# Emission order of the deferred softmax-denominator step and the context step in the fused AdaLN, attention and FFN schedule

A Trainium2 kernel in raw Bass, reviewed for correctness before it was run.

## The reference

~~~python
import numpy as np
import jax
import jax.numpy as jnp
def _softmax(x, axis=-1):
    return jax.nn.softmax(x, axis=axis)
def _gelu(x):
    return jax.nn.gelu(x, approximate=True)
def _silu(x):
    return jax.nn.silu(x)
def _sigmoid(x):
    return jax.nn.sigmoid(x)
def _layernorm(x, axis=-1, eps=1e-05):
    m = jnp.mean(x, axis=axis, keepdims=True)
    v = jnp.var(x, axis=axis, keepdims=True)
    return (x - m) / jnp.sqrt(v + eps)
def _scatter_add(tgt, idx, src, axis=0):
    return tgt.at[idx].add(src)
def _segment_sum(src, seg, n):
    return jax.ops.segment_sum(src, seg, n)
kernel_name = 'mk_adaln_attn_ffn_d1_seqx_r4_7d7228'
def setup_inputs(seed: int=0):
    np.random.seed(seed)
    _w = jnp.asarray
    def _rec_inputs():
        import jax
        import jax.numpy as jnp
        _rk = jax.random.key(seed)
        x = -0.000125 + 0.9999 * jax.random.normal(jax.random.fold_in(_rk, 1), (4, 512, 256), jnp.float32)
        _lenS = 512 - jax.random.randint(jax.random.fold_in(_rk, 7), (4,), 0, max(1, 512 // 4) + 1, jnp.int32)
        _lenS2 = 512 - jax.random.randint(jax.random.fold_in(_rk, 8), (4,), 0, max(1, 512 // 4) + 1, jnp.int32)
        cond_512 = 0.0061147 + 1.02565 * jax.random.normal(jax.random.fold_in(_rk, 11), (4, 128), jnp.float32)
        return (x, cond_512)
    x, cond_512 = _rec_inputs()
    def _L0_cond_setup():
        import jax, jax.numpy as jnp
        import numpy as np
        B, S, D, H, C = (8, 1024, 256, 64, 128)
        INIT_RANGE = 0.01
        key = jax.random.key(seed)
        ks = jax.random.split(key, 6)
        return {'hidden_states': jax.random.normal(ks[0], (B, S, D), dtype=jnp.float32), 'conditions': jax.random.normal(ks[1], (B, C), dtype=jnp.float32), 'down_project': jax.random.normal(ks[2], (D, H), dtype=jnp.float32) * INIT_RANGE, 'down_gamma': jax.random.normal(ks[3], (C, H), dtype=jnp.float32), 'down_beta': jnp.zeros((C, H), dtype=jnp.float32), 'up_project': jax.random.normal(ks[4], (H, D), dtype=jnp.float32) * INIT_RANGE, 'up_gamma': jax.random.normal(ks[5], (C, D), dtype=jnp.float32), 'up_beta': jnp.zeros((C, D), dtype=jnp.float32)}
    _L0_cond_all = _L0_cond_setup()
    _L0_cond_in = {k: v for k, v in _L0_cond_all.items() if k in ('down_project', 'down_gamma', 'down_beta', 'up_project', 'up_gamma', 'up_beta')}
    del _L0_cond_all
    def _L0_attn_setup():
        import jax, jax.numpy as jnp
        import numpy as np
        B, T, D_MODEL = (2, 256, 256)
        H, DEPTH = (8, 5)
        DH = D_MODEL // H
        key = jax.random.key(seed)
        k_x, k_wp, k_bp, k_wv, k_wo = jax.random.split(key, 5)
        x = jax.random.normal(k_x, (B, T, D_MODEL), dtype=jnp.float32)
        Wp = jax.random.normal(k_wp, (D_MODEL, H * DEPTH), dtype=jnp.float32) * 0.02
        bp = jnp.zeros((H * DEPTH,), dtype=jnp.float32)
        Wv = jax.random.normal(k_wv, (D_MODEL, D_MODEL), dtype=jnp.float32) * 0.02
        Wo = jax.random.normal(k_wo, (D_MODEL, D_MODEL), dtype=jnp.float32) * 0.02
        return {'x': x, 'Wp': Wp, 'bp': bp, 'Wv': Wv, 'Wo': Wo}
    _L0_attn_all = _L0_attn_setup()
    _L0_attn_in = {k: v for k, v in _L0_attn_all.items() if k in ('Wp', 'bp', 'Wv', 'Wo')}
    del _L0_attn_all
    def _L0_cond2_setup():
        import jax, jax.numpy as jnp
        import numpy as np
        IN_DIM = 256
        OUT_DIM = 256
        MU_DIM = 128
        K = 30
        key = jax.random.key(seed)
        k1, k2, k3, k4, k5 = jax.random.split(key, 5)
        B, S = (16, 512)
        x = jax.random.normal(k1, (B, S, IN_DIM), dtype=jnp.float32)
        mu = jax.random.normal(k2, (B, MU_DIM), dtype=jnp.float32)
        W_dec = jax.random.normal(k3, (MU_DIM, (IN_DIM + 1) * K), dtype=jnp.float32) / np.sqrt(MU_DIM)
        b_dec = jax.random.normal(k4, ((IN_DIM + 1) * K,), dtype=jnp.float32) * 0.01
        V = jax.random.normal(k5, (K, OUT_DIM), dtype=jnp.float32) / np.sqrt(K)
        return {'x': x, 'mu': mu, 'W_dec': W_dec, 'b_dec': b_dec, 'V': V}
    _L0_cond2_all = _L0_cond2_setup()
    _L0_cond2_in = {k: v for k, v in _L0_cond2_all.items() if k in ('W_dec', 'b_dec', 'V')}
    del _L0_cond2_all
    def _L0_ffn_setup():
        import jax, jax.numpy as jnp
        import numpy as np
        B, S, H, E = (2, 2048, 256, 8)
        SCALE = 0.5
        key = jax.random.key(seed)
        k1, k2 = jax.random.split(key)
        x = jax.random.normal(k1, (B, S, H), dtype=jnp.float32)
        gate_w = jax.random.normal(k2, (E, H), dtype=jnp.float32) * 0.02
        coeff = SCALE * (1.0 + 0.05 * jnp.arange(E, dtype=jnp.float32))
        expert_w = coeff[:, None, None] * jnp.eye(H, dtype=jnp.float32)
        return {'x': x, 'gate_w': gate_w, 'expert_w': expert_w}
    _L0_ffn_all = _L0_ffn_setup()
    _L0_ffn_in = {k: v for k, v in _L0_ffn_all.items() if k in ('gate_w', 'expert_w')}
    del _L0_ffn_all
    return {'x': x, 'cond_512': cond_512, 'L0_cond_down_project': _L0_cond_in['down_project'], 'L0_cond_down_gamma': _L0_cond_in['down_gamma'], 'L0_cond_down_beta': _L0_cond_in['down_beta'], 'L0_cond_up_project': _L0_cond_in['up_project'], 'L0_cond_up_gamma': _L0_cond_in['up_gamma'], 'L0_cond_up_beta': _L0_cond_in['up_beta'], 'L0_attn_Wp': _L0_attn_in['Wp'], 'L0_attn_bp': _L0_attn_in['bp'], 'L0_attn_Wv': _L0_attn_in['Wv'], 'L0_attn_Wo': _L0_attn_in['Wo'], 'L0_cond2_W_dec': _L0_cond2_in['W_dec'], 'L0_cond2_b_dec': _L0_cond2_in['b_dec'], 'L0_cond2_V': _L0_cond2_in['V'], 'L0_ffn_gate_w': _L0_ffn_in['gate_w'], 'L0_ffn_expert_w': _L0_ffn_in['expert_w']}
def reference(x, cond_512, L0_cond_down_project, L0_cond_down_gamma, L0_cond_down_beta, L0_cond_up_project, L0_cond_up_gamma, L0_cond_up_beta, L0_attn_Wp, L0_attn_bp, L0_attn_Wv, L0_attn_Wo, L0_cond2_W_dec, L0_cond2_b_dec, L0_cond2_V, L0_ffn_gate_w, L0_ffn_expert_w):
    import jax
    import jax.numpy as jnp
    def _L0_cond_ref(hidden_states, conditions, down_project, down_gamma, down_beta, up_project, up_gamma, up_beta):
        import jax, jax.numpy as jnp
        import numpy as np
        B, S, D, H, C = (8, 1024, 256, 64, 128)
        INIT_RANGE = 0.01
        dg = conditions @ down_gamma
        db = conditions @ down_beta
        ug = conditions @ up_gamma
        ub = conditions @ up_beta
        w_down = down_project[None, :, :] * dg[:, None, :] + db[:, None, :]
        down = jnp.einsum('bsd,bdh->bsh', hidden_states, w_down)
        act = jax.nn.relu(down)
        w_up = up_project[None, :, :] * ug[:, None, :] + ub[:, None, :]
        up = jnp.einsum('bsh,bhd->bsd', act, w_up)
        return up + hidden_states
    def _L0_attn_ref(x, Wp, bp, Wv, Wo):
        import jax, jax.numpy as jnp
        import numpy as np
        B, T, D_MODEL = (2, 256, 256)
        H, DEPTH = (8, 5)
        DH = D_MODEL // H
        Bx, Tx, d = x.shape
        paths = jax.nn.sigmoid(x @ Wp + bp)
        paths = paths.reshape(Bx, Tx, H, DEPTH).transpose(0, 2, 1, 3)
        pq = paths[:, :, :, None, :]
        pk = paths[:, :, None, :, :]
        agree = pq * pk + (1.0 - pq) * (1.0 - pk)
        sim = jnp.cumprod(agree, axis=-1).sum(axis=-1) / DEPTH
        mask = jnp.triu(jnp.ones((Tx, Tx), dtype=bool), k=1)
        sim = jnp.where(mask[None, None], -jnp.inf, sim)
        attn = jax.nn.softmax(sim, axis=-1)
        V = (x @ Wv).reshape(Bx, Tx, H, DH).transpose(0, 2, 1, 3)
        ctx = jnp.einsum('bhqk,bhkd->bhqd', attn, V)
        ctx = ctx.transpose(0, 2, 1, 3).reshape(Bx, Tx, d)
        return ctx @ Wo
    def _L0_cond2_ref(x, mu, W_dec, b_dec, V):
        import jax, jax.numpy as jnp
        import numpy as np
        IN_DIM = 256
        OUT_DIM = 256
        MU_DIM = 128
        K = 30
        B = mu.shape[0]
        U = (mu @ W_dec + b_dec).reshape(B, IN_DIM + 1, K)
        param = jnp.einsum('bik,kj->bij', U, V)
        weight = param[:, :-1, :]
        bias = param[:, -1, :]
        out = jnp.einsum('bsd,bde->bse', x, weight)
        out = out + bias[:, None, :]
        return out
    def _L0_ffn_ref(x, gate_w, expert_w):
        import jax, jax.numpy as jnp
        import numpy as np
        B, S, H, E = (2, 2048, 256, 8)
        SCALE = 0.5
        scores = jnp.einsum('bsh,eh->bse', x, gate_w)
        chosen = jnp.argmax(scores, axis=-1)
        onehot = jax.nn.one_hot(chosen, gate_w.shape[0], dtype=x.dtype)
        expert_out = jnp.einsum('bsh,efh->bsef', x, expert_w)
        return x + jnp.einsum('bsef,bse->bsf', expert_out, onehot)
    x = x + _L0_attn_ref(_L0_cond_ref(x, cond_512, L0_cond_down_project, L0_cond_down_gamma, L0_cond_down_beta, L0_cond_up_project, L0_cond_up_gamma, L0_cond_up_beta), L0_attn_Wp, L0_attn_bp, L0_attn_Wv, L0_attn_Wo)
    x = x + _L0_ffn_ref(_L0_cond2_ref(x, cond_512, L0_cond2_W_dec, L0_cond2_b_dec, L0_cond2_V), L0_ffn_gate_w, L0_ffn_expert_w)
    return x
_drawn_inputs = setup_inputs
def setup_inputs(seed=0):
    import zlib
    import numpy as np
    out = dict(_drawn_inputs(seed))
    spreads = {'L0_cond_down_beta': (0.0, 0.1), 'L0_cond_up_beta': (0.0, 0.1), 'L0_attn_bp': (0.0, 0.8)}
    factors = {'L0_cond_down_project': 8.0,
     'L0_cond_down_gamma': 8.0,
     'L0_cond_up_project': 3.507,
     'L0_cond_up_gamma': 3.316,
     'L0_attn_Wp': 4.167,
     'L0_cond2_b_dec': 5.494,
     'L0_ffn_gate_w': 3.769}
    for name, (base, spread) in spreads.items():
        noise = np.random.default_rng([zlib.crc32(name.encode()), seed]).standard_normal(out[name].shape)
        drawn = base * np.exp(spread * noise) if base else spread * noise
        out[name] = jnp.asarray(drawn.astype(out[name].dtype))
    for name, factor in factors.items():
        out[name] = (out[name] * factor).astype(out[name].dtype)
    return out
~~~

## The kernel before

This version deadlocked:

~~~text
DeadlockException: Deadlock detected!
simulate(): machine quiescent with 55 timeline(s) still parked — deadlock:
  core 0 I-1220: parked on DeviceAcquire { device: Engine { engine: PE, component: WAIT_STAGE }, role: OTHER, parts: DeviceParts { mask: 65535, mode: 0 } }
  core 0 I-1220: parked on SemWait { wait: SyncWait { sync_type: semaphore, id: 132, ant_name: Some("ctx_ready"), wait_mode: sem_ge_imm, wait_value: Some(4), wait_reg: None }, receive_overhead_ns: 29 }
  core 0 I-1221: parked on DeviceAcquire { device: Engine { engine: PE, component: WAIT_STAGE }, role: OTHER, parts: DeviceParts { mask: 65535, mode: 0 } }
  core 0 I-1222: parked on DeviceAcquire { device: Engine { engine: PE, component: WAIT_STAGE }, role: OTHER, parts: DeviceParts { mask: 65535, mode: 0 } }
  core 0 I-1223: parked on DeviceAcquire { device: Engine { engine: PE, component: WAIT_STAGE }, role: OTHER, parts: DeviceParts { mask: 65535, mode: 0 } }
  core 0 I-1224: parked on DeviceAcquire { device: Engine { engine: PE, component: WAIT_STAGE }, role: OTHER, parts: DeviceParts { mask: 65535, mode: 0 } }
  core 0 I-1225: parked on DeviceAcquire { device: Engine { engine: PE, component: WAIT_STAGE }, role: OTHER, parts: DeviceParts { mask: 65535, mode: 0 } }
  core 0 I-1226: parked on DeviceAcquire { device: Engine { engine: PE, component: WAIT_STAGE }, role: OTHER, parts: DeviceParts { mask: 65535, mode: 0 } }
[cut]
~~~

~~~python
from contextlib import ExitStack
import concourse.bass as bass
from concourse import mybir
F32 = mybir.dt.float32
ALU = mybir.AluOpType
ACT = mybir.ActivationFunctionType
AX_X = mybir.AxisListType.X
P = 128
B, T, D = 4, 512, 256
TT = T // P
DC = D // P
HD = 64
H, DEPTH = 8, 5
DH = D // H
NF = 2 ** DEPTH
HG = 4
NG = H // HG
K = 30
KP = 32
E = 8
CW = 2 * P
U_COLS = D * K // 4
U_PIECE = U_COLS // 4
ROWS = 2 * CW
WARM = 8
PAIRS = [(g, 0, ((0, 0, 256), (1, 128, 128)), True, True, True) for g in range(NG)]
for _g in range(NG):
    PAIRS += [(_g, 1, ((0, 256, 256), (1, 256, 256)), False, True, False),
              (_g, 1, ((2, 256, 256), (3, 384, 128)), True, False, True)]
BP = len(PAIRS)
ALL = B * BP
BC = 2 * NG
def pair(p):
    return p // BP, PAIRS[p % BP]
def chunk(p):
    return sum(pair(i)[1][5] for i in range(p))
def width(p):
    return sum(n for _, _, n in pair(p)[1][2])
def masks(p):
    return sum(pair(i)[1][3] for i in range(p + 1))
def adding(p):
    return pair(p)[1][1] == 1 and p < ALL - 1
def adds(p):
    return sum((1 if pair(i)[1][4] else 2) for i in range(p + 1) if adding(i))
def closes(p):
    return pair(p)[1][1] == 1 and pair(p)[1][5] and p < ALL - 1
def closings(p):
    return sum(closes(i) for i in range(p + 1))
ALL_T, FIRST, SECOND = (0, 1, 2, 3), (0, 1), (2, 3)
def part(b, ts):
    return 1 if ts == FIRST else b + 2
def features(b, ts):
    return [("bias", b, ts), ("tanh", b, ts), ("feat", b, ts)]
PROLOGUE = [("gdn", (0,)), ("gup", 0), ("down", 0), ("gdn", (1, 2, 3)), ("up", 0, 0), ("up", 0, 1), ("gup", 1),
            ("VL", 0, 0), ("VL", 0, 1), *features(0, FIRST), ("VL", 0, 2), ("VL", 0, 3), ("bias", 0, SECOND),
            ("phi", 0, 0, FIRST), ("phi", 0, 1, FIRST), ("tanh", 0, SECOND), ("scores", 0), ("feat", 0, SECOND),
            ("down", 1)]
EARLY_BANK = {("gdn", (0,)): 0, ("gup", 0): 1, ("down", 0): 2, ("gdn", (1, 2, 3)): 3, ("up", 0, 0): 4, ("up", 0, 1): 5,
              ("gup", 1): 0, ("VL", 0, 0): 1, ("VL", 0, 1): 2, ("VL", 0, 2): 4, ("VL", 0, 3): 5,
              ("phi", 0, 0, FIRST): 1, ("phi", 0, 1, FIRST): 2}
def after_scores(b):
    n1, prv = b + 1, b - 1
    gaps = [[] for _ in range(BP)]
    if n1 < B:
        gaps[0] += [("up", n1, 0), ("up", n1, 1)]
        gaps[4] += [("phi", n1, 0, ALL_T), ("phi", n1, 1, ALL_T)]
    if b == 0:
        gaps[0] = [("phi", b, 0, SECOND), ("phi", b, 1, SECOND)] + gaps[0]
        gaps[1] += [("U", 0)]
        gaps[2] += [("VL", n1, 2), ("VL", n1, 3)] + features(n1, ALL_T)
        gaps[3] += [("U", 2)]
        gaps[5] += [("gup", 3), ("Uadd",)]
    elif n1 < B:
        gaps[1] += [("VL", n1, 0), ("VL", n1, 1)]
        gaps[2] += [("zs", prv, ALL_T), ("zo", prv, 0), ("zo", prv, 1), ("VL", n1, 2), ("VL", n1, 3)]
    else:
        gaps[2] += [("zs", prv, ALL_T), ("zo", prv, 0), ("zo", prv, 1)]
        gaps[4] += [("zs", b, FIRST), ("zo", b, 0)]
    if prv >= 0 and n1 < B:
        gaps[5] += [("out", prv, 1)]
    return gaps
def after_context(b):
    n1, n2, prv = b + 1, b + 2, b - 1
    gaps = [[] for _ in range(BP)]
    if b == 0:
        gaps[0] += [("gup", n2)]
        gaps[1] += [("VL", n1, 0), ("VL", n1, 1)]
        gaps[2] += [("U", 1)]
        gaps[3] += [("Q",), ("U", 3)]
        gaps[4] += [("G", 0), ("ubT",)]
        gaps[5] += [("G", 1), ("down", n2), ("WoU",)]
    else:
        gaps[1] += [("zT", prv, ALL_T)]
        gaps[3] += [("zoT", prv, 0), ("zoT", prv, 1)]
        gaps[4] += [("out", prv, 0)]
        gaps[5] += [("out", prv, 2)]
    if b >= 1 and n1 < B:
        gaps[2] += features(n1, ALL_T)
    if prv >= 1:
        gaps[0] += [("out", prv - 1, 3)]
    if b >= 1 and n2 < B:
        gaps[5] += [("down", n2)]
    if b == B - 1:
        gaps[2] += [("zT", b, FIRST)]
        gaps[5] = [("zoT", b, 0), ("out", prv, 1), ("out", prv, 2), ("out", prv, 3)]
    return gaps
ORDER = list(PROLOGUE)
for _b in range(B):
    for _i, (_a, _c) in enumerate(zip(after_scores(_b), after_context(_b))):
        _p = _b * BP + _i
        if _p + 1 < ALL:
            ORDER += [("scores", _p + 1)]
        ORDER += _a + [("context", _p)]
        if _p and closes(_p - 1):
            ORDER += [("den", _p - 1)]
        ORDER += _c
        if _p + 1 < ALL and adding(_p + 1):
            ORDER += [("add", _p + 1)]
ORDER += [("zT", B - 1, SECOND), ("out", B - 1, 0), ("zs", B - 1, SECOND), ("zo", B - 1, 1),
          ("out", B - 1, 1), ("zoT", B - 1, 1), ("out", B - 1, 2), ("out", B - 1, 3)]
NO_BANK = ("scores", "context", "den", "add", "bias", "tanh", "feat", "Uadd", "zo")
EARLY = 6
WORK, _turns, _late = {}, [0] * EARLY, 0
for _n, _s in enumerate(s for s in ORDER if s[0] not in NO_BANK):
    if _s in EARLY_BANK:
        _k = EARLY_BANK[_s]
    else:
        _k, _late = 1 - _late % 2, _late + 1
    WORK[_s] = (_n, _k, _turns[_k])
    _turns[_k] += 1
EARLY_TURNS = [sum(k == i for k in EARLY_BANK.values()) for i in range(EARLY)]
def build(nc, x_tr, first, lift, vl, mix, bp, W_dec, b_dec, expert_tr, out_tr):
    with ExitStack() as ctx:
        def sb(name, shape, dt=F32):
            return ctx.enter_context(nc.sbuf_tensor(name, shape, dt))
        def ps(name, shape, dt=F32):
            return ctx.enter_context(nc.psum_tensor(name, shape, dt))
        def sem(name):
            return ctx.enter_context(nc.semaphore(name))
        first_sb = sb("first_sb", [P, KP + 2 * HD + DC * HD])
        cond_c = first_sb[:, 0:KP]
        gam_dn = first_sb[:, KP:KP + 2 * HD]
        dproj = first_sb[:, KP + 2 * HD:].rearrange("p (c h) -> p c h", c=DC)
        lift_sb = sb("lift_sb", [P, 3 * D])
        gam_up = lift_sb[:, 0:2 * D]
        uproj = lift_sb[:, 2 * D:3 * D]
        w_vl = sb("w_vl", [P, DC, D + H * DEPTH])
        mix_sb = sb("mix_sb", [P, 2 * DC * D + D + DC * P + DC * E])
        wo = mix_sb[:, 0:DC * D].rearrange("p (c n) -> p c n", c=DC)
        wo_t = mix_sb[:, DC * D:2 * DC * D].rearrange("p (c n) -> p c n", c=DC)
        v4 = mix_sb[:, 2 * DC * D:2 * DC * D + D]
        wt = mix_sb[:, 2 * DC * D + D:]
        bp_b = sb("bp_b", [P, H * DEPTH])
        wdec = sb("wdec", [P, (D + 1) * K])
        bdec = sb("bdec", [P, DC, K])
        bdec_row = sb("bdec_row", [B, K])
        ex_t = sb("ex_t", [P, E, DC, D])
        ident = sb("ident", [P, P])
        level = sb("level", [P, HG, NF])
        level_d = sb("level_d", [P, HG * NF])
        rootc = sb("rootc", [P, 1])
        ones = sb("ones", [P, DH])
        rank8 = sb("rank8", [P, TT, E])
        cond_b = sb("cond_b", [P, B, P])
        w_dn = sb("w_dn", [P, B, DC, HD])
        w_up = sb("w_up", [P, B, D])
        u_row = sb("u_row", [P, U_COLS + K])
        u_raw = sb("u_raw", [P, DC, B, K])
        u_w = sb("u_w", [P, DC, B, KP])
        ub_row = sb("ub_row", [B, TT, KP])
        ub_col = sb("ub_col", [P, B])
        wo_u = sb("wo_u", [P, DC, B * KP])
        q_bd = sb("q_bd", [P, TT, E])
        tiles = sb("tiles", [P, 2, HG, CW])
        gexp = sb("gexp", [P, 2, D])
        x_t = sb("x_t", [P, B, DC, T])
        act_t = sb("act_t", [P, T // 2])
        h_t = sb("h_t", [P, DC, T])
        v_sb = sb("v_sb", [P, 2, TT, D + H * DEPTH])
        logit = sb("logit", [P, TT, H * DEPTH])
        sign = sb("sign", [P, TT * H, DEPTH])
        feat = sb("feat", [P, TT * H, NF])
        phi_t = sb("phi_t", [P, 2, NG, T])
        prob = sb("prob", [P, 2, HG, ROWS])
        rden = sb("rden", [P, CW])
        ctx_t = sb("ctx_t", [P, 2, NG, T])
        z_t = sb("z_t", [P, P])
        z_nat = sb("z_nat", [P, TT, KP])
        smax = sb("smax", [P, TT])
        kmax = sb("kmax", [P, TT])
        hit = sb("hit", [P, TT, E])
        key = sb("key", [P, TT, E])
        pick = sb("pick", [P, TT, E])
        zo = sb("zo", [P, TT, E, KP])
        zo_t = sb("zo_t", [P, 2, T])
        u_dram = nc.dram_tensor("u_scratch", (B, D * K), F32, kind="Internal").ap()
        s_ps = ps("s_ps", [P, HG, ROWS])
        c_ps = [ps(f"c_ps{i}", [P, 2 * CW]) for i in range(2)]
        work = [ps(f"work{i}", [P, T]) for i in range(2)]
        work += [s_ps[:, h, :] for h in range(HG)]
        ld_first, ld_lift, ld_vl, ld_bp, ld_mix, ld_wdec, ld_bdec, ld_ex = [
            sem("ld_" + n) for n in ("first", "lift", "vl", "bp", "mix", "wdec", "bdec", "ex")]
        ld_x = [sem(f"ld_x{b}") for b in range(B)]
        ident_ready = sem("ident_ready")
        consts = sem("consts")
        wide_ready = sem("wide_ready")
        rootc_ready = sem("rootc_ready")
        filled = sem("filled")
        emptied = [sem(f"emptied{i}") for i in range(EARLY)]
        logit_ready = sem("logit_ready")
        sign_ready = sem("sign_ready")
        feat_ready = sem("feat_ready")
        scored = sem("scored")
        exped = sem("exped")
        masked = sem("masked")
        summed = sem("summed")
        added = sem("added")
        closed = sem("closed")
        ctx_ready = sem("ctx_ready")
        u_stored = sem("u_stored")
        u_moved = sem("u_moved")
        u_ready = sem("u_ready")
        zo_ready = sem("zo_ready")
        chain_v = sem("chain_v")
        chain_p = sem("chain_p")
        stored = sem("stored")
        def full(eng, step):
            eng.wait_ge(filled, WORK[step][0] + 1)
        def done(eng, step):
            eng.wait_ge(emptied[WORK[step][1]], WORK[step][2] + 1)
        def bank(step):
            return work[WORK[step][1]]
        def empty(step):
            return emptied[WORK[step][1]]
        block = ctx.enter_context(nc.Block())
        @block.sync
        def _(sp):
            sp.dma_start(first_sb[:], first).then_inc(ld_first, 16)
            sp.dma_start(x_t[:, 0, 0], x_tr[0, 0:P]).then_inc(ld_x[0], 16)
            sp.dma_start(w_vl[:], vl.rearrange("p (c n) -> p c n", c=DC)).then_inc(ld_vl, 16)
            sp.dma_start(wdec[0:P // 2], W_dec[0:P // 2]).then_inc(ld_wdec, 16)
            sp.dma_start(mix_sb[:], mix).then_inc(ld_mix, 16)
            sp.dma_start(x_t[:, 2], x_tr[2].rearrange("(c p) t -> p c t", p=P)).then_inc(ld_x[2], 16)
            for s in ORDER:
                if s == ("U", 3):
                    done(sp, s)
                    for j in range(4):
                        sp.dma_start(u_dram[:, U_COLS * j:U_COLS * (j + 1)], u_row[KP * j:KP * j + B, 0:U_COLS]
                                     ).then_inc(u_stored, 16)
                    sp.wait_ge(u_stored, 16 * 4)
                    for c in range(DC):
                        sp.dma_start(u_raw[:, c], u_dram[:, P * K * c:P * K * (c + 1)].rearrange(
                            "b (p k) -> p b k", k=K)).then_inc(u_moved, 16)
                elif s[0] == "out":
                    _, b, i = s
                    c, half = i % DC, slice(CW * (i // DC), CW * (i // DC + 1))
                    done(sp, s)
                    sp.dma_start(out_tr[b, P * c:P * (c + 1), half], x_t[:, b, c, half]).then_inc(stored, 16)
            sp.wait_ge(stored, 16 * TT * B)
        @block.gpsimd
        def _(pool):
            nc.gpsimd.memset(ident[:], 0.0).then_inc(chain_p, 1)
            pool.wait_ge(chain_p, 1)
            nc.gpsimd.affine_select(out=ident[:], in_=ident[:], compare_op=ALU.not_equal, fill=1.0, base=0,
                                    pattern=[[-1, P]], channel_multiplier=1).then_inc(ident_ready, 1)
            for m in range(DEPTH + 1):
                lo, hi = (0, 1) if m == 0 else (2 ** (m - 1), 2 ** m)
                c = (2.0 ** (1 - max(m, 1)) - 2.0 ** -DEPTH) / DEPTH
                nc.gpsimd.memset(level[:, :, lo:hi], c ** 0.5)
            for e in range(E):
                nc.gpsimd.memset(rank8[:, :, e:e + 1], float(E - e))
            nc.gpsimd.memset(feat[:, :, 0:1], 1.0)
            nc.gpsimd.memset(ones[:], 1.0)
            nc.gpsimd.memset(q_bd[:], 0.0)
            nc.gpsimd.memset(u_w[:], 0.0)
            nc.gpsimd.memset(ub_row[:], 0.0).then_inc(consts, 1)
            pool.dma_start(bp_b[:], bp.rearrange("(a n) -> a n", a=1).broadcast_to([P, H * DEPTH])
                           ).then_inc(ld_bp, 16)
            pool.dma_start(bdec[:], b_dec[0:D * K].rearrange("(c p k) -> p c k", p=P, k=K)).then_inc(ld_bdec, 16)
            pool.dma_start(bdec_row[:], b_dec[D * K:].rearrange("(a k) -> a k", a=1).broadcast_to([B, K])
                           ).then_inc(ld_bdec, 16)
            for s in ORDER:
                if s[0] == "scores" and pair(s[1])[1][3]:
                    p = s[1]
                    pool.wait_ge(exped, p + 1)
                    tri = prob[:, p % 2].rearrange("p h (s q) -> p h s q", s=2)[:, :, :, 0:P]
                    nc.gpsimd.affine_select(out=tri, in_=tri, compare_op=ALU.is_ge, fill=0.0, base=0,
                                            pattern=[[0, HG], [0, 2], [1, P]], channel_multiplier=-1
                                            ).then_inc(masked, 1)
                elif s[0] == "zo" and s[1] < B - 1:
                    _, b, hf = s
                    done(pool, ("zs", b, ALL_T))
                    for t in (2 * hf, 2 * hf + 1):
                        ins = nc.gpsimd.tensor_tensor(zo[:, t], z_nat[:, t:t + 1, :].broadcast_to([P, E, KP]),
                                                      pick[:, t, :].unsqueeze(2).broadcast_to([P, E, KP]), ALU.mult)
                    ins.then_inc(zo_ready, 1)
        @block.scalar
        def _(act):
            act.dma_start(x_t[:, 0, 1], x_tr[0, P:2 * P]).then_inc(ld_x[0], 16)
            act.dma_start(lift_sb[:], lift).then_inc(ld_lift, 16)
            act.dma_start(x_t[:, 1], x_tr[1].rearrange("(c p) t -> p c t", p=P)).then_inc(ld_x[1], 16)
            act.dma_start(wdec[P // 2:P], W_dec[P // 2:P]).then_inc(ld_wdec, 16)
            act.dma_start(ex_t[:], expert_tr.rearrange("e (c p) f -> p e c f", p=P)).then_inc(ld_ex, 16)
            act.dma_start(x_t[:, 3], x_tr[3].rearrange("(c p) t -> p c t", p=P)).then_inc(ld_x[3], 16)
            for s in ORDER:
                if s[0] == "scores":
                    p = s[1]
                    act.wait_ge(scored, p + 1)
                    if p >= 2:
                        act.wait_ge(summed, p - 1)
                        if adding(p - 2):
                            act.wait_ge(added, adds(p - 2))
                    nc.scalar.activation(prob[:, p % 2, :, 0:width(p)], s_ps[:, :, 0:width(p)], ACT.Exp
                                         ).then_inc(exped, 1)
                elif s[0] == "down":
                    full(act, s)
                    nc.scalar.activation(act_t[:], bank(s)[:, 0:T // 2], ACT.Relu).then_inc(empty(s), 1)
                elif s[0] == "VL":
                    _, b, t = s
                    full(act, s)
                    nc.scalar.copy(v_sb[:, b % 2, t, :], bank(s)[:, 0:D + H * DEPTH]).then_inc(empty(s), 1)
                elif s[0] == "tanh":
                    _, b, ts = s
                    act.wait_ge(logit_ready, part(b, ts))
                    if b >= 1:
                        act.wait_ge(feat_ready, part(b, ts) - 1)
                    nc.scalar.activation(sign[:, H * ts[0]:H * (ts[-1] + 1)],
                                         logit[:, ts[0]:ts[-1] + 1].rearrange("p t (h l) -> p (t h) l", l=DEPTH),
                                         ACT.Tanh, scale=0.5).then_inc(sign_ready, 1)
                elif s[0] == "phi" and s[2] == 0:
                    _, b, g, ts = s
                    tok = slice(P * ts[0], P * (ts[-1] + 1))
                    if b == 0:
                        act.wait_ge(rootc_ready, 1)
                    full(act, s)
                    nc.scalar.activation(phi_t[:, b % 2, g, tok], bank(s)[:, tok], ACT.Copy, scale=rootc[:]
                                         ).then_inc(empty(s), 1)
                elif s[0] == "zT":
                    _, b, ts = s
                    rows = slice(KP * ts[0], KP * (ts[-1] + 1))
                    if b == 0:
                        done(act, ("ubT",))
                    full(act, s)
                    nc.scalar.activation(z_t[rows, :], bank(s)[rows, 0:P], ACT.Identity, bias=ub_col[rows, b:b + 1]
                                         ).then_inc(empty(s), 1)
                elif s[0] == "zoT":
                    full(act, s)
                    nc.scalar.copy(zo_t[:, :, CW * s[2]:CW * (s[2] + 1)], bank(s)[:].rearrange("p (e t) -> p e t", e=2)
                                   ).then_inc(empty(s), 1)
        @block.vector
        def _(dve):
            links = [0]
            def link(ins):
                links[0] += 1
                ins.then_inc(chain_v, 1)
                dve.wait_ge(chain_v, links[0])
            def normalise(m):
                b, g, half = m // BC, m % NG, m % BC // NG
                if m >= 1:
                    dve.wait_ge(ctx_ready, m)
                link(nc.vector.reciprocal(rden[:], c_ps[m % 2][:, CW:2 * CW]))
                nc.vector.tensor_tensor(ctx_t[:, b % 2, g, CW * half:CW * (half + 1)], c_ps[m % 2][:, 0:CW], rden[:],
                                        ALU.mult).then_inc(ctx_ready, 1)
            dve.wait_ge(ld_first, 16)
            nc.vector.tensor_copy(cond_b[:], cond_c[:, 0:B].unsqueeze(2).broadcast_to([P, B, P])).then_inc(wide_ready, 1)
            dve.wait_ge(consts, 1)
            dve.wait_ge(ident_ready, 1)
            link(nc.vector.tensor_tensor(level_d[:], level[:].rearrange("p h f -> p (h f)"), ident[:], ALU.mult))
            nc.vector.reduce_sum(rootc[:], level_d[:], AX_X).then_inc(rootc_ready, 1)
            for s in ORDER:
                kind = s[0]
                if kind == "gdn":
                    g = bank(s)[:].rearrange("p (b n) -> p b n", b=B)
                    full(dve, s)
                    bs, n = slice(s[1][0], s[1][-1] + 1), len(s[1])
                    link(nc.vector.tensor_tensor(w_dn[:, bs], dproj[:].unsqueeze(1).broadcast_to([P, n, DC, HD]),
                                                 g[:, bs, 0:HD].unsqueeze(2).broadcast_to([P, n, DC, HD]), ALU.mult))
                    nc.vector.tensor_tensor(w_dn[:, bs], w_dn[:, bs],
                                            g[:, bs, HD:2 * HD].unsqueeze(2).broadcast_to([P, n, DC, HD]), ALU.add
                                            ).then_inc(empty(s), 1)
                elif kind == "gup":
                    b = s[1]
                    dve.wait_ge(ld_lift, 16)
                    full(dve, s)
                    link(nc.vector.tensor_tensor(w_up[:, b, :], uproj[:], bank(s)[:, 0:D], ALU.mult))
                    nc.vector.tensor_tensor(w_up[:, b, :], w_up[:, b, :], bank(s)[:, D:2 * D], ALU.add
                                            ).then_inc(empty(s), 1)
                elif kind == "up":
                    _, b, j = s
                    full(dve, s)
                    half = slice(T // 2 * j, T // 2 * (j + 1))
                    nc.vector.tensor_tensor(h_t[:, :, half], bank(s)[:].rearrange("p (c t) -> p c t", c=DC),
                                            x_t[:, b, :, half], ALU.add).then_inc(empty(s), 1)
                elif kind == "bias":
                    _, b, ts = s
                    span = slice(ts[0], ts[-1] + 1)
                    if ts == FIRST:
                        dve.wait_ge(ld_bp, 16)
                    if b >= 1:
                        dve.wait_ge(sign_ready, part(b, ts) - 1)
                    done(dve, ("VL", b, ts[-1]))
                    nc.vector.tensor_tensor(logit[:, span], v_sb[:, b % 2, span, D:],
                                            bp_b[:].unsqueeze(1).broadcast_to([P, len(ts), H * DEPTH]), ALU.add
                                            ).then_inc(logit_ready, 1)
                elif kind == "phi" and s[2] == 1:
                    _, b, g, ts = s
                    tok = slice(P * ts[0], P * (ts[-1] + 1))
                    full(dve, s)
                    nc.vector.tensor_scalar(phi_t[:, b % 2, g, tok], bank(s)[:, tok], rootc[:], None, op0=ALU.mult
                                            ).then_inc(empty(s), 1)
                elif kind == "Q":
                    full(dve, s)
                    for j in range(TT):
                        ins = nc.vector.tensor_copy(q_bd[KP * j:KP * j + KP, j, :], bank(s)[KP * j:KP * j + KP, 0:E])
                    ins.then_inc(empty(s), 1)
                elif kind == "U":
                    m = s[1]
                    if m == 3:
                        dve.wait_ge(ld_bdec, 32)
                        full(dve, s)
                        nc.vector.tensor_tensor(ub_row[:, :, 0:K],
                                                bank(s)[0:B, U_PIECE:U_PIECE + K].unsqueeze(1).broadcast_to([B, TT, K]),
                                                bdec_row[:].unsqueeze(1).broadcast_to([B, TT, K]), ALU.add)
                    full(dve, s)
                    nc.vector.tensor_copy(u_row[:, U_PIECE * m:U_PIECE * (m + 1)], bank(s)[:, 0:U_PIECE]
                                          ).then_inc(empty(s), 1)
                elif kind == "ubT":
                    full(dve, s)
                    nc.vector.tensor_copy(ub_col[:], bank(s)[:, 0:B]).then_inc(empty(s), 1)
                elif kind == "Uadd":
                    dve.wait_ge(u_moved, 16 * DC)
                    for c in range(DC):
                        ins = nc.vector.tensor_tensor(u_w[:, c, :, 0:K], u_raw[:, c],
                                                      bdec[:, c:c + 1, :].broadcast_to([P, B, K]), ALU.add)
                    ins.then_inc(u_ready, 1)
                elif kind == "WoU":
                    full(dve, s)
                    nc.vector.tensor_copy(wo_u[:].rearrange("p c n -> p (c n)"), bank(s)[:, 0:DC * P]
                                          ).then_inc(empty(s), 1)
                elif kind == "G":
                    full(dve, s)
                    nc.vector.tensor_tensor(gexp[:, s[1], :], bank(s)[:, 0:D], v4[:], ALU.add
                                            ).then_inc(empty(s), 1)
                elif kind == "context":
                    p = s[1]
                    if pair(p)[1][5] and not closes(p):
                        dve.wait_ge(summed, p + 1)
                        normalise(chunk(p))
                elif kind == "den":
                    dve.wait_ge(closed, closings(s[1]))
                    normalise(chunk(s[1]))
                elif kind == "add":
                    p = s[1]
                    both = prob[:, p % 2].rearrange("p h (s q) -> p h s q", s=2)
                    acc = tiles[:, chunk(p) % 2]
                    if pair(p)[1][4]:
                        dve.wait_ge(exped, p + 1)
                        nc.vector.tensor_tensor(acc, both[:, :, 0, :], both[:, :, 1, :], ALU.add).then_inc(added, 1)
                    else:
                        dve.wait_ge(masked, masks(p))
                        dve.wait_ge(added, adds(p) - 2)
                        nc.vector.tensor_tensor(acc, acc, both[:, :, 0, :], ALU.add).then_inc(added, 1)
                        dve.wait_ge(added, adds(p) - 1)
                        nc.vector.tensor_tensor(acc[:, :, P:CW], acc[:, :, P:CW], both[:, :, 1, 0:P], ALU.add
                                                ).then_inc(added, 1)
                elif kind == "zs":
                    _, b, ts = s
                    nt = len(ts)
                    span = slice(ts[0], ts[-1] + 1)
                    sc = bank(s)[:, P:P + nt * E].rearrange("p (t e) -> p t e", e=E)
                    full(dve, s)
                    if b >= 1:
                        dve.wait_ge(zo_ready, 2 * b)
                    nc.vector.tensor_copy(z_nat[:, span, :].rearrange("p t k -> p (t k)"), bank(s)[:, 0:KP * nt])
                    link(nc.vector.reduce_max(smax[:, span], sc, AX_X))
                    link(nc.vector.tensor_tensor(hit[:, span], sc,
                                                 smax[:, span].unsqueeze(2).broadcast_to([P, nt, E]), ALU.is_ge))
                    link(nc.vector.tensor_tensor(key[:, span], hit[:, span], rank8[:, span], ALU.mult))
                    link(nc.vector.reduce_max(kmax[:, span], key[:, span], AX_X))
                    nc.vector.tensor_tensor(pick[:, span], key[:, span],
                                            kmax[:, span].unsqueeze(2).broadcast_to([P, nt, E]),
                                            ALU.is_equal).then_inc(empty(s), 1)
                elif kind == "zo" and s[1] == B - 1:
                    _, b, hf = s
                    done(dve, ("zs", b, SECOND if hf else FIRST))
                    for t in (2 * hf, 2 * hf + 1):
                        ins = nc.vector.tensor_tensor(zo[:, t], z_nat[:, t:t + 1, :].broadcast_to([P, E, KP]),
                                                      pick[:, t, :].unsqueeze(2).broadcast_to([P, E, KP]), ALU.mult)
                    ins.then_inc(zo_ready, 1)
                elif kind == "out":
                    _, b, i = s
                    full(dve, s)
                    c, half = i % DC, slice(CW * (i // DC), CW * (i // DC + 1))
                    nc.vector.tensor_tensor(x_t[:, b, c, half], bank(s)[:, 0:CW], x_t[:, b, c, half], ALU.add
                                            ).then_inc(empty(s), 1)
                elif kind == "feat":
                    _, b, ts = s
                    rows = slice(H * ts[0], H * (ts[-1] + 1))
                    dve.wait_ge(sign_ready, part(b, ts))
                    if b >= 1:
                        full(dve, ("phi", b - 1, NG - 1, SECOND if b == 1 else ALL_T))
                    link(nc.vector.tensor_copy(feat[:, rows, 1:2], sign[:, rows, 0:1]))
                    for i in range(1, DEPTH):
                        n = 2 ** i
                        ins = nc.vector.tensor_tensor(feat[:, rows, n:2 * n], feat[:, rows, 0:n],
                                                      sign[:, rows, i:i + 1].broadcast_to([P, H * len(ts), n]),
                                                      ALU.mult)
                        if i < DEPTH - 1:
                            link(ins)
                    ins.then_inc(feat_ready, 1)
        @block.tensor
        def _(pe):
            def mm(o, w, r, start=True, stop=True):
                return nc.tensor.matmul(o, w, r, start=start, stop=stop, skip_group_check=True)
            def tiled(o, w, r, start, stop):
                for j in range(P // DH):
                    part = slice(DH * j, DH * (j + 1))
                    ins = mm(o[part], w[:, part], r, start=start, stop=stop)
                return ins
            def scores(p):
                b, (g, _, units, _, first, _) = pair(p)
                if p == 0:
                    for k in range(2, EARLY):
                        pe.wait_ge(emptied[k], EARLY_TURNS[k])
                else:
                    pe.wait_ge(exped, p)
                if p % BP < NG:
                    done(pe, ("phi", b, g, ALL_T if b else FIRST))
                elif b == 0 and first:
                    done(pe, ("phi", b, g, SECOND))
                for i, (kt, q0, n) in enumerate(units):
                    for h in range(HG):
                        rows = slice(NF * h, NF * (h + 1))
                        ins = mm(s_ps[:, h, CW * i:CW * i + n], phi_t[rows, b % 2, g, P * kt:P * (kt + 1)],
                                 phi_t[rows, b % 2, g, q0:q0 + n])
                ins.then_inc(scored, 1)
            def denominators(p):
                m = chunk(p)
                pe.wait_ge(added, adds(p))
                for h in range(HG):
                    ins = mm(c_ps[m % 2][DH * h:DH * (h + 1), CW:2 * CW], ones[:], tiles[:, m % 2, h, :],
                             start=False, stop=(p < ALL - 1))
                return ins
            def context(p):
                b, (g, half, units, diagonal, first, last) = pair(p)
                m = chunk(p)
                pe.wait_ge(exped, p + 1)
                if diagonal:
                    pe.wait_ge(masked, masks(p))
                if first and m >= 2:
                    pe.wait_ge(ctx_ready, m - 1)
                if p % BP == 0:
                    done(pe, ("VL", b, TT - 1))
                if p == ALL - 1:
                    denominators(p)
                for i, (kt, q0, n) in enumerate(units):
                    lo = q0 % CW
                    for h in range(HG):
                        ins = mm(c_ps[m % 2][DH * h:DH * (h + 1), lo:lo + n],
                                 v_sb[:, b % 2, kt, DH * (HG * g + h):DH * (HG * g + h + 1)],
                                 prob[:, p % 2, h, CW * i:CW * i + n], start=(kt == 0), stop=(last and i == 1))
                    if half and p < ALL - 1:
                        continue
                    for h in range(HG):
                        ins = mm(c_ps[m % 2][DH * h:DH * (h + 1), CW + lo:CW + lo + n], ones[:],
                                 prob[:, p % 2, h, CW * i:CW * i + n], start=False, stop=(last and i == 1))
                ins.then_inc(summed, 1)
            pe.wait_ge(ident_ready, 1)
            for _ in range(WARM):
                mm(c_ps[0][:, 0:P], ident[:], ident[:])
            for s in ORDER:
                kind = s[0]
                if kind == "scores":
                    scores(s[1])
                    continue
                if kind == "context":
                    if s[1] == 0:
                        pe.wait_ge(consts, 1)
                    context(s[1])
                    continue
                if kind == "den":
                    denominators(s[1]).then_inc(closed, 1)
                    continue
                if kind in NO_BANK:
                    continue
                _, k, turn = WORK[s]
                o = bank(s)
                if turn:
                    pe.wait_ge(emptied[k], turn)
                if kind == "gdn":
                    pe.wait_ge(wide_ready, 1)
                    for b in s[1]:
                        ins = mm(o[:, P * b:P * (b + 1)], cond_b[:, b, :], gam_dn[:])
                elif kind == "gup":
                    if s[1] == 0:
                        pe.wait_ge(ld_lift, 16)
                    ins = mm(o[:], cond_b[:, s[1], :], gam_up[:])
                elif kind == "down":
                    b = s[1]
                    if b <= 1:
                        done(pe, ("gdn", (0,) if b == 0 else (1, 2, 3)))
                    pe.wait_ge(ld_x[b], 16 if b else 32)
                    for c in range(DC):
                        for j in range(4):
                            ins = mm(o[DH * j:DH * (j + 1), 0:T // 2], w_dn[:, b, c, DH * (j % 2):DH * (j % 2 + 1)],
                                     x_t[:, b, c, T // 2 * (j // 2):T // 2 * (j // 2 + 1)],
                                     start=(c == 0), stop=(c == DC - 1))
                elif kind == "up":
                    _, b, j = s
                    if j == 0:
                        done(pe, ("gup", b))
                        done(pe, ("down", b))
                    for c in range(DC):
                        ins = mm(o[:, T // 2 * c:T // 2 * (c + 1)], w_up[HD * j:HD * (j + 1), b, P * c:P * (c + 1)],
                                 act_t[HD * j:HD * (j + 1), :])
                elif kind == "VL":
                    _, b, t = s
                    if t == 0:
                        if b == 0:
                            pe.wait_ge(ld_vl, 16)
                        done(pe, ("up", b, 0))
                        done(pe, ("up", b, 1))
                    for c in range(DC):
                        ins = tiled(o[:, 0:D + H * DEPTH], h_t[:, c, P * t:P * (t + 1)], w_vl[:, c, :],
                                    start=(c == 0), stop=(c == DC - 1))
                elif kind == "phi":
                    _, b, g, ts = s
                    pe.wait_ge(feat_ready, part(b, ts))
                    for t in ts:
                        ins = nc.tensor.transpose(
                            o[:, P * t:P * (t + 1)],
                            feat[:, H * t + HG * g:H * t + HG * (g + 1), :].rearrange("p h f -> p (h f)"), ident[:])
                elif kind == "Q":
                    pe.wait_ge(ld_mix, 16)
                    for c in range(DC):
                        ins = mm(o[:, 0:E], wt[:, P * c:P * (c + 1)], wt[:, DC * P + E * c:DC * P + E * (c + 1)],
                                 start=(c == 0), stop=(c == DC - 1))
                elif kind == "U":
                    m = s[1]
                    if m == 0:
                        pe.wait_ge(ld_wdec, 32)
                    for j in range(4):
                        lo = U_COLS * j + U_PIECE * m
                        ins = mm(o[KP * j:KP * (j + 1), 0:U_PIECE], cond_c[:], wdec[:, lo:lo + U_PIECE])
                    if m == 3:
                        ins = mm(o[0:KP, U_PIECE:U_PIECE + K], cond_c[:], wdec[:, D * K:(D + 1) * K])
                elif kind == "ubT":
                    done(pe, ("U", 3))
                    ins = nc.tensor.transpose(o[:, 0:B], ub_row[:].rearrange("b j k -> b (j k)"), ident[0:B, 0:B])
                elif kind == "WoU":
                    pe.wait_ge(u_ready, 1)
                    pe.wait_ge(ld_mix, 16)
                    for c in range(DC):
                        for d in range(DC):
                            ins = tiled(o[:, P * c:P * (c + 1)], wo_t[:, d, P * c:P * (c + 1)],
                                        u_w[:, d].rearrange("p b k -> p (b k)"), start=(d == 0), stop=(d == DC - 1))
                elif kind == "G":
                    pe.wait_ge(ld_mix, 16)
                    pe.wait_ge(ld_ex, 16)
                    for hc in range(DC):
                        for j in range(4):
                            ins = mm(o[KP * j:KP * (j + 1), 0:D], wt[:, P * hc:P * hc + KP],
                                     ex_t[:, 4 * s[1] + j, hc, :], start=(hc == 0), stop=(hc == DC - 1))
                elif kind == "zT":
                    _, b, ts = s
                    if b == 0:
                        done(pe, ("ubT",))
                        done(pe, ("WoU",))
                    pe.wait_ge(ctx_ready, BC * b + (NG if ts == FIRST else BC))
                    for c in range(2 * DC):
                        for t in ts:
                            tok = slice(P * t, P * (t + 1))
                            w = u_w[:, c, b, :] if c < DC else wo_u[:, c - DC, KP * b:KP * (b + 1)]
                            r = x_t[:, b, c, tok] if c < DC else ctx_t[:, b % 2, c - DC, tok]
                            ins = mm(o[KP * t:KP * (t + 1), 0:P], w, r, start=(c == 0), stop=(c == 2 * DC - 1))
                elif kind == "zs":
                    _, b, ts = s
                    done(pe, ("zT", b, ts))
                    if b == 0:
                        done(pe, ("Q",))
                    rows = slice(KP * ts[0], KP * (ts[-1] + 1))
                    nc.tensor.transpose(o[:, 0:KP * len(ts)], z_t[rows, :], ident[rows, rows])
                    ins = mm(o[:, P:P + len(ts) * E], z_t[rows, :],
                             q_bd[rows, ts[0]:ts[-1] + 1].rearrange("p t e -> p (t e)"))
                elif kind == "zoT":
                    _, b, hf = s
                    pe.wait_ge(zo_ready, 2 * b + hf + 1)
                    for e in range(2):
                        for i in range(2):
                            ins = nc.tensor.transpose(
                                o[:, CW * e + P * i:CW * e + P * (i + 1)],
                                zo[:, 2 * hf + i, 4 * e:4 * e + 4, :].rearrange("p e k -> p (e k)"), ident[:])
                elif kind == "out":
                    _, b, i = s
                    if b == 0 and i == 0:
                        done(pe, ("G", 0))
                        done(pe, ("G", 1))
                    row, half = slice(P * (i % DC), P * (i % DC + 1)), slice(CW * (i // DC), CW * (i // DC + 1))
                    for c in range(2 * DC):
                        if c == DC:
                            done(pe, ("zoT", b, i // DC))
                        w = wo[:, c, row] if c < DC else gexp[:, c - DC, row]
                        r = ctx_t[:, b % 2, c, half] if c < DC else zo_t[:, c - DC, half]
                        ins = tiled(o[:, 0:CW], w, r, start=(c == 0), stop=(c == 2 * DC - 1))
                ins.then_inc(filled, 1)
def kernel(**inputs):
    import numpy as np
    import concourse.bacc as bacc
    from concourse.bass_utils import run_bass_kernel_spmd as run
    def halves(a):
        return np.concatenate([a[P * c:P * (c + 1)] for c in range(DC)], axis=1)
    def padded(a, rows):
        return np.concatenate([a, np.zeros((rows - a.shape[0], a.shape[1]), a.dtype)], axis=0)
    a = {n.removeprefix("L0_"): np.asarray(v) for n, v in inputs.items()}
    v4 = np.concatenate([padded(a["cond2_V"], KP)] * 4, axis=0)
    given = {
        "x_tr": a["x"].transpose(0, 2, 1),
        "first": np.concatenate([padded(a["cond_512"], KP).T, a["cond_down_gamma"], a["cond_down_beta"],
                                 halves(a["cond_down_project"])], axis=1),
        "lift": np.concatenate([a["cond_up_gamma"], a["cond_up_beta"],
                                np.concatenate([a["cond_up_project"]] * 2, axis=0)], axis=1),
        "vl": halves(np.concatenate([a["attn_Wv"], a["attn_Wp"]], axis=1)),
        "mix": np.concatenate([halves(a["attn_Wo"]), halves(a["attn_Wo"].T), v4, halves(v4.T),
                               halves(a["ffn_gate_w"].T)], axis=1),
        "bp": a["attn_bp"],
        "W_dec": a["cond2_W_dec"],
        "b_dec": a["cond2_b_dec"],
        "expert_tr": a["ffn_expert_w"].transpose(0, 2, 1),
    }
    nc = bacc.Bacc("TRN2", target_bir_lowering=False, num_devices=1)
    arrays, args = {}, []
    for name, laid in given.items():
        arrays["in_" + name] = np.ascontiguousarray(laid)
        args.append(nc.dram_tensor("in_" + name, laid.shape, mybir.dt.from_np(laid.dtype), kind="ExternalInput").ap())
    args.append(nc.dram_tensor("out_x", (B, D, T), F32, kind="ExternalOutput").ap())
    build(nc, *args)
    out = run(nc, [arrays], core_ids=[0]).results[0]["out_x"]
    return np.ascontiguousarray(out.transpose(0, 2, 1))
~~~

## The change

The kernel walks one global list, `ORDER`, on every engine. For the second query half, the Vector engine sums the probability tiles first, so that one short group of ones-matmuls (`den`) gives the softmax denominators. The change emits `("den", _p - 1)` before `("context", _p)`. The Vector engine then normalises the closed chunk before the next chunk and meets the `ctx_ready` counts in ascending order.

~~~diff
--- before.py
+++ after.py
@@ -109,11 +109,12 @@
     for _i, (_a, _c) in enumerate(zip(after_scores(_b), after_context(_b))):
         _p = _b * BP + _i
         if _p + 1 < ALL:
             ORDER += [("scores", _p + 1)]
-        ORDER += _a + [("context", _p)]
+        ORDER += _a
         if _p and closes(_p - 1):
             ORDER += [("den", _p - 1)]
+        ORDER += [("context", _p)]
         ORDER += _c
         if _p + 1 < ALL and adding(_p + 1):
             ORDER += [("add", _p + 1)]
 ORDER += [("zT", B - 1, SECOND), ("out", B - 1, 0), ("zs", B - 1, SECOND), ("zo", B - 1, 1),
~~~

## The check

The check is the build for the chip, then a run in the instruction-level simulator with its race detector on. The run must end, and the outputs must be finite and agree with the reference within bounds. The ways it can end:

A. it passes
B. a data race: two accesses to the same memory (SBUF, PSUM or DRAM) that nothing orders, a PSUM bank conflict among them
C. a semaphore race: a wait that different increments can meet, or an increment or clear that is not ordered with a wait and can change what the wait sees
D. deadlock or hang: instructions wait on each other for ever, whether the build finds the cycle, the simulator stops, or the run times out
E. NaN or inf turns up in an output or on the way
F. wrong values: finite, but they differ from the reference by more than the check allows
G. a read of memory that was never written or still holds another tile's data, or an access out of bounds
H. the build refuses the kernel: no space, an operand or instruction that the hardware rules do not allow, or a check of the builder such as low-precision accumulation
I. the chip stops the program with an error

## The review, before the run

**The old stall.** At p=6 the Vector engine met `context(6)` first. `normalise(4)` waits `ctx_ready >= 4`, but the fourth increment comes from `normalise(3)`, which sat in the later `den(5)`. PE then parked in `context(7)`. The new normalise order is 0, 1, den(3)→2, den(5)→3, context(6)→4, 5, and so on, up to den(21)→14 and context(23)→15. It is monotone, so this cycle is gone.

**Other waits touched by the move.**
- PE `den(p-1)` waits `added >= adds(p-1)`. That add is emitted after `context(p-2)`, so it is earlier.
- `closed` has one increment per closing pair, and `closings(p)` matches it.
- `context` waits `ctx_ready >= m - 1`. For m=4 it needs chunk 2, from den(3). For m=5 it needs chunk 3, from den(5). Both are earlier.
- `scores` on ScalarE waits `summed >= p-1` and `adds(p-2)`, both earlier.
- `den` and `context` are both in `NO_BANK`, so `WORK` turns do not move.

**PSUM.** `den(p-1)` and `context(p)` use opposite `c_ps` banks. The kt=0 matmul has `start=True` and clears the bits of its bank and quadrant (the Trainium skill's page "PSUM — Partial Sum Buffer"). The later `start=False` denominator therefore overwrites first, as intended. There are 4+2+2 banks in all, which fits.

**prob and tiles.** `exp(p)` waits for context and add of p-2. The mask is covered through `masked`. `tiles[m%2]` is rewritten only after the Vector engine has waited on `closed`. The sum kt0+kt1+kt2, plus kt3 on the upper 128 columns, is the full denominator.

**ctx_t.** `normalise(4b)` writes half 0 while `out(b-2,3)` still has to read half 1. These are disjoint, and later chunks follow that `out` on the Vector engine.

**zo_t, the least trusted place.** The earlier run stopped at `context(7)`, so the last batch's schedule never ran. `zo_t` is `[P, 2, T]`. The 2 is the expert group, so there is one copy, split only by token half. For b=3, `after_context` gives:

`gaps[5] = [("zoT", b, 0), ("out", prv, 1), ("out", prv, 2), ("out", prv, 3)]`

- `("zoT", 3, 0)`: ScalarE waits only `full(act, s)`, then writes `zo_t[:, :, 0:256]` with batch 3's data.
- `("out", 2, 1)`: `i // DC` is 0, so PE reads `zo_t[:, c - DC, 0:256]` and needs batch 2's data. It is issued after `zoT(3,0)`.
- PE's guard is `done(pe, ("zoT", b, i // DC))` with b=2. The older copy already satisfied it, so it says nothing about the new one.
- Late work banks alternate: `out(2,0)` has bank k, `zoT(3,0)` has 1-k and `out(2,1)` has k. The turn wait of `out(2,1)` is therefore on `out(2,0)`. Only `out(2,2)` waits for the bank of `zoT(3,0)`.
- `filled` orders ScalarE's copy after the transposes, but not after the matmuls of `out(2,1)` that follow them.

Nothing orders the ScalarE write against the PE read of the same SBUF columns. The copy probably lands during the c=0,1 matmuls. Batch 2's output rows 128:256, tokens 0:256, would then mix in batch 3's expert term, so the values would be wrong too.

Earlier batches are safe. There `out(prv,1)` sits in `after_scores` gap 5, and the next `zoT` is a batch later. In the last batch that line is skipped by `n1 < B`. In the tail, `zoT(3,1)` follows `out(2,2)` and `out(2,3)` on PE, so half 1 is safe.

**Semaphores.** `zo_ready` passes from Pool to the Vector engine behind `wait_ge(zo_ready, 2 * b)`. The `emptied` turns are serialised by PE. No ambiguous wait was found.

**Chances.** A 6%, B 79%, C 2%, D 3%, E 1%, F 7%, G 1%, H 1%, I 0%.

Forecast: B

## The result

The version failed with a data race.

~~~text
RaceCondition: Single-core race (core 0)
WRITE(zo_t) without proper synchronization with prior op READ(zo_t) which is PE instruction #1011, but this WRITE is only synchronized with PE instructions through #1000.
Prior Instruction I-2010 :  PE Matmult out=[dt.float32@work1_set+32768:[[512, 32], [1, 256]]] in=[dt.float32@zo_t_set:[[1024, 128], [1, 256]], dt.float32@gexp_set+192:[[512, 128], [1, 32]]] start_tensor_calc=False stop_tensor_calc=False tile_size=(128, 32) tile_position=(0, 64) 
Current Instruction I-357 : ACT TensorCopy wait:S[filled]>=77 out=[dt.float32@zo_t_set:[[1024, 128], [512, 2], [1, 256]]] in=[dt.float32@work0_set:[[512, 128], [1, 512]]]  update:S[emptied0]++1
~~~

## The repair

A later version passed the same check. Against the failing version:

~~~diff
--- before.py
+++ after.py
@@ -102,7 +102,7 @@
         gaps[5] += [("down", n2)]
     if b == B - 1:
         gaps[2] += [("zT", b, FIRST)]
-        gaps[5] = [("zoT", b, 0), ("out", prv, 1), ("out", prv, 2), ("out", prv, 3)]
+        gaps[5] = [("out", prv, 1), ("zoT", b, 0), ("out", prv, 2), ("out", prv, 3)]
     return gaps
 ORDER = list(PROLOGUE)
 for _b in range(B):
~~~

## Why

The fault is the order of one list line in `after_context`, for the last batch:

`gaps[5] = [("zoT", b, 0), ("out", prv, 1), ("out", prv, 2), ("out", prv, 3)]`

With b=3 this puts `zoT(3,0)` ahead of `out(2,1)`. `zo_t` is `[P, 2, T]` with no batch index. The first step overwrites token half 0, and the second still needs batch 2's data in that half.

**Identifying the two instructions.** Steps that use a bank number 14 in the prologue, 22 for b=0, and 16 each for b=1 and b=2. The b=3 steps therefore start at 68: `out(1,3)` 68, `zT(2)` 69, `zs(2)` 70, `zT(3,FIRST)` 71, `zoT(2,0)` 72, `zoT(2,1)` 73, `zs(3,FIRST)` 74, `out(2,0)` 75, `zoT(3,0)` 76, `out(2,1)` 77.

`full(act, s)` waits for the step number plus one. The printed `wait:S[filled]>=77` is therefore `zoT(3,0)`. Thirteen steps have early banks, so step 76 is late number 63, bank 0, and step 77 is late number 64, bank 1. The message agrees: it shows `work0_set` and `emptied0` for the copy, and `work1_set` for the matmul.

The matmul reads `gexp_set+192`, which is expert group 0 and column 128 + 64. That is `i % DC` = 1, with c = `DC` and j = 2 in `tiled`. It is the eleventh matmul of `out(2,1)`, after four for c=0, four for c=1, then j=0 and j=1. It is also eleven past #1000, which fits #1000 being the last transpose of `zoT(3,0)`.

**Why nothing orders them.** PE signals `filled` at the end of `zoT(3,0)` and goes straight on to `out(2,1)`. ScalarE is released by the same signal, and `full(act, s)` is its only wait before writing `zo_t[:, :, 0:256]`. PE's guard is `done(pe, ("zoT", b, i // DC))` with b=2. It was met by the old copy and says nothing about the new one. The bank turn does not order the two, because `out(2,1)` follows `out(2,0)` in bank 1. A turn on the bank of `zoT(3,0)` would have ordered them the wrong way, with the overwrite before the read.

**The repair.** One line changes: `("out", prv, 1)` moves before `("zoT", b, 0)`. `zoT(3,0)` becomes step 77 and waits `filled >= 78`. PE works in order and raises `filled` only after the last matmul of `out(2,1)`, so the existing wait now covers every read of batch 2's half 0. This is a real ordering, so it cures the race. `out(2,2)` and `out(2,3)` read half 1, which is rewritten by `zoT(3,1)` in the tail, after both.

**The reviewed change.** Moving `den` before `context` did not create this race, since the line was already in the earlier version. In that version the Vector engine waits in `normalise(4)` at `context(6)` for the fourth `ctx_ready`. That increment stands later on the same engine, at `den(5)`. PE then parked at `context(7)`, before the last batch. The repaired version keeps the moved `den` and passes.

**Not settled.** Whether output values were wrong in the failing run is not shown, because the detector stopped it first.

## On a chip

Yes, it could: ScalarE may overwrite `zo_t` while TensorE still has matmuls of `out(2,1)` to run, so batch 2's rows 128:256, tokens 0:256, could take in batch 3's expert data. The Trainium skill's page "Trainium Architecture — The Big Picture" says engines run in parallel, ordered only by semaphores, and calls unsynchronised access to the same memory a real hazard. How often the timing would give wrong values on a chip was not run.

## The review in hindsight

The forecast was right, and so were the buffer, both instructions and the missing order. The deciding step was to read the last batch's `gaps[5]` against the guard `done(pe, ("zoT", b, i // DC))` with b=2 and to see that "The older copy already satisfied it, so it says nothing about the new one." Working out that the bank turn of `out(2,1)` falls on `out(2,0)` ruled out an accidental ordering, which would have put the overwrite before the read and made the failure settled wrong values instead of a race. The printed banks agree with it. Noting that the last batch had never run kept the search from ending at the edited lines.

One sentence went further than the evidence: "The copy probably lands during the c=0,1 matmuls." The tool names a read at c = `DC`, j = 2 as prior to the write, so in the simulator the copy was recorded later than that. The conclusion that "the values would be wrong too" rested on that timing guess and is not shown by the run. It did not affect the letter.

## What to carry to other kernels

When a change removes a deadlock, review the whole schedule past the point where the old run stopped, because that code has not yet been exercised. For a single-copy buffer refilled per batch, check the overwrite as well as the fill: a writer on another engine than the reader must wait on a signal that is raised only after the last read of the old data has completed. A reader's guard that an earlier fill already satisfied does not hold back the next fill. Special cases for the first or last batch deserve their own trace, since they can reverse an order that every other batch keeps.
